# Splitting the last output tile of the final group into two column halves across TensorE, VectorE and the stores, with a shorter PE warm-up

A Trainium2 kernel in raw Bass, reviewed for correctness before it was run.

## The reference

~~~python
import numpy as np
import jax
import jax.numpy as jnp
def _softmax(x, axis=-1):
    return jax.nn.softmax(x, axis=axis)
def _gelu(x):
    return jax.nn.gelu(x, approximate=True)
def _silu(x):
    return jax.nn.silu(x)
def _sigmoid(x):
    return jax.nn.sigmoid(x)
def _layernorm(x, axis=-1, eps=1e-05):
    m = jnp.mean(x, axis=axis, keepdims=True)
    v = jnp.var(x, axis=axis, keepdims=True)
    return (x - m) / jnp.sqrt(v + eps)
def _scatter_add(tgt, idx, src, axis=0):
    return tgt.at[idx].add(src)
def _segment_sum(src, seg, n):
    return jax.ops.segment_sum(src, seg, n)
kernel_name = 'mk_adaln_ffn_d1_seqx_r4_022e07'
def setup_inputs(seed: int=0):
    np.random.seed(seed)
    _w = jnp.asarray
    def _rec_inputs():
        import jax
        import jax.numpy as jnp
        _rk = jax.random.key(seed)
        x = -8.015e-05 + 0.9999 * jax.random.normal(jax.random.fold_in(_rk, 1), (16, 256, 512), jnp.float32)
        _lenS = 256 - jax.random.randint(jax.random.fold_in(_rk, 7), (16,), 0, max(1, 256 // 4) + 1, jnp.int32)
        _lenS2 = 256 - jax.random.randint(jax.random.fold_in(_rk, 8), (16,), 0, max(1, 256 // 4) + 1, jnp.int32)
        cond_1024 = 0.00191187 + 0.999416 * jax.random.normal(jax.random.fold_in(_rk, 11), (16, 256), jnp.float32)
        return (x, cond_1024)
    x, cond_1024 = _rec_inputs()
    def _L0_cond_setup():
        import jax, jax.numpy as jnp
        import numpy as np
        B, N, V_DIM, Q_DIM = (64, 100, 512, 256)
        key = jax.random.key(seed)
        k1, k2, k3, k4 = jax.random.split(key, 4)
        v = jax.random.normal(k1, (B, N, V_DIM), dtype=jnp.float32)
        q = jax.random.normal(k2, (B, Q_DIM), dtype=jnp.float32)
        W3 = jax.random.normal(k3, (Q_DIM, V_DIM), dtype=jnp.float32) * (1.0 / np.sqrt(Q_DIM))
        b3 = jnp.zeros((V_DIM,), dtype=jnp.float32)
        W2 = jax.random.normal(k4, (V_DIM, V_DIM), dtype=jnp.float32) * (1.0 / np.sqrt(V_DIM))
        b2 = jnp.zeros((V_DIM,), dtype=jnp.float32)
        return {'v': v, 'q': q, 'W3': W3, 'b3': b3, 'W2': W2, 'b2': b2}
    _L0_cond_all = _L0_cond_setup()
    _L0_cond_in = {k: v for k, v in _L0_cond_all.items() if k in ('W3', 'b3', 'W2', 'b2')}
    del _L0_cond_all
    def _L0_ffn_setup():
        import jax, jax.numpy as jnp
        import numpy as np
        def ternary_quantize(t, threshold, scale):
            return jnp.where(t > threshold, scale, jnp.where(t < -threshold, -scale, 0.0)).astype(t.dtype)
        key = jax.random.key(seed)
        k1, k2, k3 = jax.random.split(key, 3)
        B, S, D = (4, 1024, 512)
        x = jax.random.normal(k1, (B, S, D), dtype=jnp.float32)
        weight = jax.random.normal(k2, (D, D), dtype=jnp.float32) * 0.02
        rram_variation = jax.random.normal(k3, (D, D), dtype=jnp.float32) * 0.05
        return {'x': x, 'weight': weight, 'rram_variation': rram_variation}
    _L0_ffn_all = _L0_ffn_setup()
    _L0_ffn_in = {k: v for k, v in _L0_ffn_all.items() if k in ('weight', 'rram_variation')}
    del _L0_ffn_all
    return {'x': x, 'cond_1024': cond_1024, 'L0_cond_W3': _L0_cond_in['W3'], 'L0_cond_b3': _L0_cond_in['b3'], 'L0_cond_W2': _L0_cond_in['W2'], 'L0_cond_b2': _L0_cond_in['b2'], 'L0_ffn_weight': _L0_ffn_in['weight'], 'L0_ffn_rram_variation': _L0_ffn_in['rram_variation']}
def reference(x, cond_1024, L0_cond_W3, L0_cond_b3, L0_cond_W2, L0_cond_b2, L0_ffn_weight, L0_ffn_rram_variation):
    import jax
    import jax.numpy as jnp
    def _L0_cond_ref(v, q, W3, b3, W2, b2):
        import jax, jax.numpy as jnp
        import numpy as np
        B, N, V_DIM, Q_DIM = (64, 100, 512, 256)
        q_emb = jax.nn.relu(q @ W3 + b3)
        n = v.shape[1]
        v_sum = jnp.sum(v, axis=1, keepdims=True)
        x = (n * v + v_sum) * q_emb[:, None, :]
        return jax.nn.relu(x @ W2 + b2)
    def _L0_ffn_ref(x, weight, rram_variation):
        import jax, jax.numpy as jnp
        import numpy as np
        def ternary_quantize(t, threshold, scale):
            return jnp.where(t > threshold, scale, jnp.where(t < -threshold, -scale, 0.0)).astype(t.dtype)
        TH_X, SC_X = (0.33, 0.5)
        TH_W, SC_W = (0.2, 0.6)
        x_q = ternary_quantize(x, TH_X, SC_X)
        w_q = ternary_quantize(weight, TH_W, SC_W)
        w_rram = w_q + rram_variation
        return jnp.einsum('bsd,od->bso', x_q, w_rram)
    x = x + _L0_ffn_ref(_L0_cond_ref(x, cond_1024, L0_cond_W3, L0_cond_b3, L0_cond_W2, L0_cond_b2), L0_ffn_weight, L0_ffn_rram_variation)
    return x
_drawn_inputs = setup_inputs
def setup_inputs(seed=0):
    import zlib
    import numpy as np
    out = dict(_drawn_inputs(seed))
    spreads = {'L0_cond_b3': (0.0, 0.1), 'L0_cond_b2': (0.0, 2.0)}
    factors = {}
    for name, (base, spread) in spreads.items():
        noise = np.random.default_rng([zlib.crc32(name.encode()), seed]).standard_normal(out[name].shape)
        drawn = base * np.exp(spread * noise) if base else spread * noise
        out[name] = jnp.asarray(drawn.astype(out[name].dtype))
    for name, factor in factors.items():
        out[name] = (out[name] * factor).astype(out[name].dtype)
    return out
~~~

## The kernel before

This version passed the check below.

~~~python
import concourse.bass as bass
from concourse import mybir
from contextlib import ExitStack
def adaln_ffn_kernel(
    nc: bass.Bass,
    x: bass.AP,
    cond: bass.AP,
    w3: bass.AP,
    b3: bass.AP,
    w2: bass.AP,
    b2: bass.AP,
    weight: bass.AP,
    rram: bass.AP,
    out: bass.AP,
):
    F32 = mybir.dt.float32
    F32R = mybir.dt.float32r
    ALU = mybir.AluOpType
    ACT = mybir.ActivationFunctionType
    AX = mybir.AxisListType
    B, N, D = x.shape
    C = cond.shape[1]
    P = 128
    BLK = 32
    QUADS = P // BLK
    KD = D // P
    KC = C // P
    GB = 2
    GT = GB * N
    GROUPS = B // GB
    TILES = GT // P
    NB = N // BLK
    FQ = D // QUADS
    CQ = C // QUADS
    OB = D // BLK
    DMA = 16
    WARM, WARM_2 = 11, 14
    TH_X, SC_X = 0.33, 0.5
    TH_W, SC_W = 0.2, 0.6
    x_rows = x.rearrange("b n d -> (b n) d")
    out_rows = out.rearrange("b n d -> (b n) d")
    x_split = x_rows.rearrange("(g n t) (q f) -> g q t n f", n=GB * NB, t=BLK, q=QUADS)
    x_tiles = x_rows.rearrange("(g c p) d -> g p c d", c=TILES, p=P)
    out_tiles = out_rows.rearrange("(g c p) d -> g c p d", c=TILES, p=P)
    w2_chunks = w2.rearrange("(p j) n -> p j n", j=KD)
    w3_chunks = w3.rearrange("(p j) n -> p j n", j=KC)
    b2_chunks = b2.rearrange("(p j) -> p j", j=KD)
    b3_chunks = b3.rearrange("(p j) -> p j", j=KD)
    weight_split = weight.rearrange("(n t) (q f) -> q t n f", t=BLK, q=QUADS)
    rram_split = rram.rearrange("(n t) (q f) -> q t n f", t=BLK, q=QUADS)
    ctx = ExitStack()
    with ctx:
        def sbuf(name, shape, dt=F32):
            return ctx.enter_context(nc.sbuf_tensor(name, shape, dt))
        def psum(name, shape):
            return ctx.enter_context(nc.psum_tensor(name, shape, F32))
        def sem(name):
            return ctx.enter_context(nc.semaphore(name))
        x_in = sbuf("x_in", [P, 2, GB * NB, FQ])
        x_res = sbuf("x_res", [P, 2, TILES, D])
        xT = sbuf("xT", [P, 2, KD, GT])
        hid = sbuf("hid", [P, 2, KD, GT], F32R)
        x_sum = sbuf("x_sum", [P, GB, KD])
        coef = sbuf("coef", [P, 2, GB, KD])
        q_scale = sbuf("q_scale", [P, B, KD])
        q_emb = sbuf("q_emb", [P, B, KD])
        cond_in = sbuf("cond_in", [BLK, C])
        qT = sbuf("qT", [P, KD, BLK])
        condT = sbuf("condT", [P, KC, BLK])
        b2_col = sbuf("b2_col", [P, KD])
        b3_col = sbuf("b3_col", [P, KD])
        w2_sb = sbuf("w2_sb", [P, KD, D])
        w3_sb = sbuf("w3_sb", [P, KC, D])
        w_in = sbuf("w_in", [P, OB, FQ])
        r_in = sbuf("r_in", [P, OB, FQ])
        w_low = sbuf("w_low", [P, OB, FQ])
        warm = sbuf("warm", [P, D], mybir.dt.bfloat16)
        act_warm = sbuf("act_warm", [1, 1])
        wT = sbuf("wT", [P, KD, D])
        wT_hi = sbuf("wT_hi", [P, KD, D], F32R)
        wT_lo = sbuf("wT_lo", [P, KD, D], F32R)
        hid_ps = [psum(f"hid_ps{m}", [P, GT]) for m in range(KD)]
        out_ps = [psum(f"out_ps{c}", [P, D]) for c in range(TILES)]
        q_ps = out_ps[0][0:BLK]
        def chunk_columns(w, m):
            return w.rearrange("p (c m) -> p m c", m=KD)[:, m]
        s_x_in = [sem(f"x_in_loaded{s}") for s in range(2)]
        s_x_res = [sem(f"x_res_loaded{s}") for s in range(2)]
        s_stored = [sem(f"stored{s}") for s in range(2)]
        s_x_first = sem("first_batch_loaded")
        s_cond_zero = sem("cond_zeroed")
        s_cond = sem("cond_loaded")
        s_b2 = sem("b2_loaded")
        s_b3 = sem("b3_loaded")
        s_w3 = sem("w3_loaded")
        s_w2 = [sem(f"w2_loaded{k}") for k in range(KD)]
        s_w = sem("weight_loaded")
        s_r = sem("rram_loaded")
        s_condT = sem("cond_transposed")
        s_q_ps = sem("q_product_ready")
        s_qT = sem("q_transposed")
        s_q = sem("q_ready")
        s_q_scale = sem("q_scaled")
        s_xT = sem("x_transposed")
        s_sum = sem("x_summed")
        s_coef = sem("coef_ready")
        s_xs = sem("x_scaled")
        s_hid_ps = sem("hidden_product_ready")
        s_hid = sem("hidden_ready")
        s_out_ps = sem("out_product_ready")
        s_out = sem("out_tile_ready")
        s_wstep = sem("weight_step_done")
        s_warm = sem("warm_zeroed")
        s_wT = sem("weight_transposed")
        s_whi = sem("weight_hi_ready")
        s_wlo = sem("weight_lo_ready")
        block = ctx.enter_context(nc.Block())
        @block.sync
        def _(sp):
            def load_x_in(t, s):
                for q in (0, 2, 1, 3):
                    sp.dma_start(x_in[q * BLK:(q + 1) * BLK, s], x_split[2 * t + s, q]).then_inc(s_x_in[s], DMA)
            def load_x_res(t, s):
                sp.dma_start(x_res[:, s], x_tiles[2 * t + s]).then_inc(s_x_res[s], DMA)
            def store(t, s):
                for c in range(TILES):
                    sp.wait_ge(s_out, TILES * (2 * t + s) + c + 1)
                    sp.dma_start(out_tiles[2 * t + s, c], x_res[:, s, c]).then_inc(s_stored[s], DMA)
            def reload_x_in(t, s):
                sp.wait_ge(s_xT, GB * (2 * (t - 1) + s + 1))
                load_x_in(t, s)
            def reload_x_res(t, s):
                sp.wait_ge(s_stored[s], DMA * TILES * t)
                load_x_res(t, s)
            sp.dma_start(w3_sb[:], w3_chunks).then_inc(s_w3, DMA)
            for b in range(GB):
                if b == 1:
                    for k in range(KD):
                        sp.dma_start(w2_sb[:, k], w2_chunks[:, k]).then_inc(s_w2[k], DMA)
                for q in (0, 2, 1, 3):
                    sp.dma_start(x_in[q * BLK:(q + 1) * BLK, 0, b * NB:(b + 1) * NB],
                                 x_split[0, q, :, b * NB:(b + 1) * NB]).then_inc(s_x_in[0] if b else s_x_first, DMA)
            load_x_in(0, 1)
            for q in range(QUADS):
                sp.dma_start(w_in[q * BLK:(q + 1) * BLK], weight_split[q]).then_inc(s_w, DMA)
            for q in range(QUADS):
                sp.dma_start(r_in[q * BLK:(q + 1) * BLK], rram_split[q]).then_inc(s_r, DMA)
            load_x_res(0, 0)
            reload_x_in(1, 0)
            load_x_res(0, 1)
            with sp.Fori(0, GROUPS // 2 - 2) as t:
                reload_x_in(t + 1, 1)
                store(t, 0)
                reload_x_res(t + 1, 0)
                reload_x_in(t + 2, 0)
                store(t, 1)
                reload_x_res(t + 1, 1)
            last = GROUPS // 2 - 1
            reload_x_in(last, 1)
            store(last - 1, 0)
            reload_x_res(last, 0)
            store(last - 1, 1)
            reload_x_res(last, 1)
            store(last, 0)
            store(last, 1)
            for s in range(2):
                sp.wait_ge(s_stored[s], DMA * TILES * GROUPS // 2)
        @block.gpsimd
        def _(pool):
            pool.dma_start(b3_col[:], b3_chunks).then_inc(s_b3, DMA)
            pool.dma_start(b2_col[:], b2_chunks).then_inc(s_b2, DMA)
        @block.scalar
        def _(act):
            act.wait_ge(s_cond_zero, 1)
            act.dma_start(cond_in[0:B], cond).then_inc(s_cond, DMA)
            act.wait_ge(s_warm, 1)
            nc.scalar.activation(act_warm[:], warm[0:1, 0:1], ACT.Relu)
            act.wait_ge(s_q, KD)
            nc.scalar.mul(q_scale[:], q_emb[:], float(N)).then_inc(s_q_scale, 1)
            act.wait_ge(s_q_scale, 1)
            def scale(t, s):
                for b in range(GB):
                    act.wait_ge(s_coef, GB * (2 * t + s) + b + 1)
                    for k in range(KD):
                        part = xT[:, s, k, b * N:(b + 1) * N]
                        nc.scalar.activation(part, part, ACT.Identity, bias=coef[:, s, b, k:k + 1],
                                             scale=q_scale[:, GB * (2 * t + s) + b, k:k + 1]).then_inc(s_xs, 1)
            scale(0, 0)
            scale(0, 1)
            act.wait_ge(s_wT, 1)
            nc.scalar.copy(wT_hi[:], wT[:]).then_inc(s_whi, 1)
            with act.Fori(0, GROUPS // 2 - 1) as t:
                scale(t + 1, 0)
                scale(t + 1, 1)
        @block.vector
        def _(dve):
            def embed():
                dve.wait_ge(s_q_ps, 1)
                for q in range(QUADS):
                    nc.vector.transpose(qT[q * BLK:(q + 1) * BLK],
                                        q_ps[:, q * FQ:(q + 1) * FQ].rearrange("p (r j) -> p j r", j=KD)
                                        ).then_inc(s_qT, 1)
                dve.wait_ge(s_b3, DMA)
                dve.wait_ge(s_qT, QUADS)
                for m in range(KD):
                    nc.vector.tensor_scalar(q_emb[:, :, m], qT[:, m, 0:B], b3_col[:, m:m + 1], 0.0,
                                            ALU.add, ALU.max).then_inc(s_q, 1)
            def prepare(t, s, recycled, first=False):
                for b in range(GB):
                    n = GB * (2 * t + s) + b
                    rows = slice(b * NB, (b + 1) * NB)
                    if first and b == 0:
                        dve.wait_ge(s_x_first, DMA * QUADS)
                    else:
                        dve.wait_ge(s_x_in[s], DMA * QUADS * (t + 1))
                    if recycled:
                        dve.wait_ge(s_hid_ps, KD * (2 * (t - 1) + s + 1))
                    nc.vector.transpose(
                        xT[:, s, :, b * N:(b + 1) * N].rearrange("p j (n t) -> p n j t", t=BLK),
                        x_in[:, s, rows].rearrange("p n (r j) -> p n j r", r=BLK)).then_inc(s_xT, 1)
                    dve.wait_ge(s_xT, n + 1)
                    nc.vector.tensor_reduce(x_sum[:, b], xT[:, s, :, b * N:(b + 1) * N],
                                            AX.X, ALU.add).then_inc(s_sum, 1)
                    dve.wait_ge(s_sum, n + 1)
                    if first and b == 0:
                        embed()
                        dve.wait_ge(s_q, KD)
                    nc.vector.tensor_tensor(coef[:, s, b], x_sum[:, b], q_emb[:, n], ALU.mult).then_inc(s_coef, 1)
            def quantize(t, s):
                for m in range(KD):
                    dve.wait_ge(s_hid_ps, KD * (2 * t + s) + m + 1)
                    nc.vector.tensor_scalar(hid[:, s, m], hid_ps[m][:], b2_col[:, m:m + 1], TH_X,
                                            ALU.add, ALU.is_gt).then_inc(s_hid, 1)
            def finish(t, s):
                dve.wait_ge(s_x_res[s], DMA * (t + 1))
                for c in range(TILES):
                    dve.wait_ge(s_out_ps, TILES * (2 * t + s) + c + 1)
                    nc.vector.scalar_tensor_tensor(x_res[:, s, c], out_ps[c][:], SC_X, x_res[:, s, c],
                                                   ALU.mult, ALU.add).then_inc(s_out, 1)
            nc.vector.memset(cond_in[:], 0.0).then_inc(s_cond_zero, 1)
            nc.vector.memset(warm[:], 0.0).then_inc(s_warm, 1)
            dve.wait_ge(s_cond, DMA)
            for q in range(QUADS):
                nc.vector.transpose(condT[q * BLK:(q + 1) * BLK],
                                    cond_in[:, q * CQ:(q + 1) * CQ].rearrange("p (r j) -> p j r", j=KC)
                                    ).then_inc(s_condT, 1)
            prepare(0, 0, False, first=True)
            prepare(0, 1, False)
            dve.wait_ge(s_w, QUADS * DMA)
            nc.vector.tensor_scalar(w_low[:], w_in[:], -TH_W, None, ALU.is_lt).then_inc(s_wstep, 1)
            dve.wait_ge(s_wstep, 1)
            nc.vector.scalar_tensor_tensor(w_in[:], w_in[:], TH_W, w_low[:],
                                           ALU.is_gt, ALU.subtract).then_inc(s_wstep, 1)
            dve.wait_ge(s_r, QUADS * DMA)
            dve.wait_ge(s_wstep, 2)
            nc.vector.scalar_tensor_tensor(w_in[:], w_in[:], SC_W, r_in[:],
                                           ALU.mult, ALU.add).then_inc(s_wstep, 1)
            dve.wait_ge(s_b2, DMA)
            quantize(0, 0)
            dve.wait_ge(s_wstep, 3)
            nc.vector.transpose(wT[:].rearrange("p j (n t) -> p n j t", t=BLK),
                                w_in[:].rearrange("p n (r j) -> p n j r", r=BLK)).then_inc(s_wT, 1)
            dve.wait_ge(s_whi, 1)
            nc.vector.tensor_tensor(wT_lo[:], wT[:], wT_hi[:].bitcast(F32), ALU.subtract).then_inc(s_wlo, 1)
            with dve.Fori(0, GROUPS // 2 - 1) as t:
                prepare(t + 1, 0, True)
                quantize(t, 1)
                finish(t, 0)
                prepare(t + 1, 1, True)
                quantize(t + 1, 0)
                finish(t, 1)
            last = GROUPS // 2 - 1
            quantize(last, 1)
            finish(last, 0)
            finish(last, 1)
        @block.tensor
        def _(pe):
            pe.wait_ge(s_warm, 1)
            for _ in range(WARM):
                nc.tensor.matmul(out_ps[TILES - 1][:], warm[:, 0:P], warm[:], start=True, stop=True)
            pe.wait_ge(s_condT, QUADS)
            pe.wait_ge(s_w3, DMA)
            for k in range(KC):
                mm = nc.tensor.matmul(q_ps, condT[:, k], w3_sb[:, k], start=(k == 0), stop=(k == KC - 1))
            mm.then_inc(s_q_ps, 1)
            for _ in range(WARM_2):
                nc.tensor.matmul(out_ps[TILES - 1][:], warm[:, 0:P], warm[:], start=True, stop=True)
            def hidden(t, s):
                pe.wait_ge(s_xs, GB * KD * (2 * t + s + 1))
                for m in range(KD):
                    pe.wait_ge(s_hid, KD * (2 * t + s - 1) + m + 1)
                    for k in range(KD):
                        mm = nc.tensor.matmul(hid_ps[m][:], chunk_columns(w2_sb[:, k], m), xT[:, s, k],
                                              start=(k == 0), stop=(k == KD - 1))
                    mm.then_inc(s_hid_ps, 1)
            def project(t, s, first):
                pe.wait_ge(s_hid, KD * (2 * t + s + 1))
                for c in range(TILES):
                    if not first:
                        pe.wait_ge(s_out, TILES * (2 * t + s - 1) + c + 1)
                    for k in range(KD):
                        for w in (wT_lo, wT_hi):
                            mm = nc.tensor.matmul(out_ps[c][:], hid[:, s, k, c * P:(c + 1) * P], w[:, k],
                                                  start=(k == 0 and w is wT_lo), stop=(k == KD - 1 and w is wT_hi))
                    mm.then_inc(s_out_ps, 1)
            for k in range(KD):
                pe.wait_ge(s_w2[k], DMA)
                pe.wait_ge(s_xs, k + 1)
                for m in range(KD):
                    nc.tensor.matmul(hid_ps[m][:, 0:N], chunk_columns(w2_sb[:, k], m), xT[:, 0, k, 0:N],
                                     start=(k == 0), stop=(k == KD - 1))
            pe.wait_ge(s_xs, 2 * KD)
            for m in range(KD):
                for k in range(KD):
                    mm = nc.tensor.matmul(hid_ps[m][:, N:GT], chunk_columns(w2_sb[:, k], m), xT[:, 0, k, N:GT],
                                          start=(k == 0), stop=(k == KD - 1))
                mm.then_inc(s_hid_ps, 1)
            hidden(0, 1)
            pe.wait_ge(s_wlo, 1)
            project(0, 0, True)
            with pe.Fori(0, GROUPS // 2 - 1) as t:
                hidden(t + 1, 0)
                project(t, 1, False)
                hidden(t + 1, 1)
                project(t + 1, 0, False)
            project(GROUPS // 2 - 1, 1, False)
_INS = ["x", "cond_1024", "L0_cond_W3", "L0_cond_b3", "L0_cond_W2", "L0_cond_b2", "L0_ffn_weight",
        "L0_ffn_rram_variation"]
def kernel(**inputs):
    import numpy as np
    import concourse.bacc as bacc
    from concourse import mybir as mb
    from concourse.bass_utils import run_bass_kernel_spmd
    nc = bacc.Bacc("TRN2", target_bir_lowering=False, num_devices=1)
    arrays, args = {}, []
    for name in _INS:
        a = np.ascontiguousarray(inputs[name])
        arrays[f"in_{name}"] = a
        args.append(nc.dram_tensor(f"in_{name}", a.shape, mb.dt.from_np(a.dtype), kind="ExternalInput").ap())
    shape = inputs["x"].shape
    args.append(nc.dram_tensor("out", shape, mb.dt.float32, kind="ExternalOutput").ap())
    adaln_ffn_kernel(nc, *args)
    r = run_bass_kernel_spmd(nc, [arrays], core_ids=[0])
    return r.results[0]["out"]
~~~

## The change

The change shortens the tail of the kernel. The last 128-row tile of the last group is projected, finished and stored as two 256-column halves, so VectorE can add the residual to the first half and SP can store it while TensorE still computes the second half. `project`, `finish` and `store` take a `tiles` argument that leaves the last tile out, and `LAST_COLS` drives the two halves on each engine. The first run of warm-up matmuls also drops from 11 to 8.

~~~diff
--- before.py
+++ after.py
@@ -33,9 +33,10 @@
     FQ = D // QUADS
     CQ = C // QUADS
     OB = D // BLK
     DMA = 16
-    WARM, WARM_2 = 11, 14
+    WARM, WARM_2 = 8, 14
+    LAST_COLS = (slice(0, D // 2), slice(D // 2, D))
     TH_X, SC_X = 0.33, 0.5
     TH_W, SC_W = 0.2, 0.6
     x_rows = x.rearrange("b n d -> (b n) d")
     out_rows = out.rearrange("b n d -> (b n) d")
@@ -121,10 +122,10 @@
                 for q in (0, 2, 1, 3):
                     sp.dma_start(x_in[q * BLK:(q + 1) * BLK, s], x_split[2 * t + s, q]).then_inc(s_x_in[s], DMA)
             def load_x_res(t, s):
                 sp.dma_start(x_res[:, s], x_tiles[2 * t + s]).then_inc(s_x_res[s], DMA)
-            def store(t, s):
-                for c in range(TILES):
+            def store(t, s, tiles=TILES):
+                for c in range(tiles):
                     sp.wait_ge(s_out, TILES * (2 * t + s) + c + 1)
                     sp.dma_start(out_tiles[2 * t + s, c], x_res[:, s, c]).then_inc(s_stored[s], DMA)
             def reload_x_in(t, s):
                 sp.wait_ge(s_xT, GB * (2 * (t - 1) + s + 1))
@@ -161,11 +162,15 @@
             reload_x_res(last, 0)
             store(last - 1, 1)
             reload_x_res(last, 1)
             store(last, 0)
-            store(last, 1)
-            for s in range(2):
-                sp.wait_ge(s_stored[s], DMA * TILES * GROUPS // 2)
+            store(last, 1, TILES - 1)
+            for h, cols in enumerate(LAST_COLS):
+                sp.wait_ge(s_out, TILES * GROUPS + h)
+                sp.dma_start(out_tiles[GROUPS - 1, TILES - 1, :, cols],
+                             x_res[:, 1, TILES - 1, cols]).then_inc(s_stored[1], DMA)
+            sp.wait_ge(s_stored[0], DMA * TILES * GROUPS // 2)
+            sp.wait_ge(s_stored[1], DMA * (TILES * GROUPS // 2 + 1))
         @block.gpsimd
         def _(pool):
             pool.dma_start(b3_col[:], b3_chunks).then_inc(s_b3, DMA)
             pool.dma_start(b2_col[:], b2_chunks).then_inc(s_b2, DMA)
@@ -230,11 +235,11 @@
                 for m in range(KD):
                     dve.wait_ge(s_hid_ps, KD * (2 * t + s) + m + 1)
                     nc.vector.tensor_scalar(hid[:, s, m], hid_ps[m][:], b2_col[:, m:m + 1], TH_X,
                                             ALU.add, ALU.is_gt).then_inc(s_hid, 1)
-            def finish(t, s):
+            def finish(t, s, tiles=TILES):
                 dve.wait_ge(s_x_res[s], DMA * (t + 1))
-                for c in range(TILES):
+                for c in range(tiles):
                     dve.wait_ge(s_out_ps, TILES * (2 * t + s) + c + 1)
                     nc.vector.scalar_tensor_tensor(x_res[:, s, c], out_ps[c][:], SC_X, x_res[:, s, c],
                                                    ALU.mult, ALU.add).then_inc(s_out, 1)
             nc.vector.memset(cond_in[:], 0.0).then_inc(s_cond_zero, 1)
@@ -271,9 +276,13 @@
                 finish(t, 1)
             last = GROUPS // 2 - 1
             quantize(last, 1)
             finish(last, 0)
-            finish(last, 1)
+            finish(last, 1, TILES - 1)
+            for h, cols in enumerate(LAST_COLS):
+                dve.wait_ge(s_out_ps, TILES * GROUPS + h)
+                nc.vector.scalar_tensor_tensor(x_res[:, 1, TILES - 1, cols], out_ps[TILES - 1][:, cols], SC_X,
+                                               x_res[:, 1, TILES - 1, cols], ALU.mult, ALU.add).then_inc(s_out, 1)
         @block.tensor
         def _(pe):
             pe.wait_ge(s_warm, 1)
             for _ in range(WARM):
@@ -292,18 +301,20 @@
                     for k in range(KD):
                         mm = nc.tensor.matmul(hid_ps[m][:], chunk_columns(w2_sb[:, k], m), xT[:, s, k],
                                               start=(k == 0), stop=(k == KD - 1))
                     mm.then_inc(s_hid_ps, 1)
-            def project(t, s, first):
+            def project_tile(s, c, cols=slice(0, D)):
+                for k in range(KD):
+                    for w in (wT_lo, wT_hi):
+                        mm = nc.tensor.matmul(out_ps[c][:, cols], hid[:, s, k, c * P:(c + 1) * P], w[:, k, cols],
+                                              start=(k == 0 and w is wT_lo), stop=(k == KD - 1 and w is wT_hi))
+                mm.then_inc(s_out_ps, 1)
+            def project(t, s, first, tiles=TILES):
                 pe.wait_ge(s_hid, KD * (2 * t + s + 1))
-                for c in range(TILES):
+                for c in range(tiles):
                     if not first:
                         pe.wait_ge(s_out, TILES * (2 * t + s - 1) + c + 1)
-                    for k in range(KD):
-                        for w in (wT_lo, wT_hi):
-                            mm = nc.tensor.matmul(out_ps[c][:], hid[:, s, k, c * P:(c + 1) * P], w[:, k],
-                                                  start=(k == 0 and w is wT_lo), stop=(k == KD - 1 and w is wT_hi))
-                    mm.then_inc(s_out_ps, 1)
+                    project_tile(s, c)
             for k in range(KD):
                 pe.wait_ge(s_w2[k], DMA)
                 pe.wait_ge(s_xs, k + 1)
                 for m in range(KD):
@@ -322,9 +333,12 @@
                 hidden(t + 1, 0)
                 project(t, 1, False)
                 hidden(t + 1, 1)
                 project(t + 1, 0, False)
-            project(GROUPS // 2 - 1, 1, False)
+            project(GROUPS // 2 - 1, 1, False, TILES - 1)
+            pe.wait_ge(s_out, TILES * (GROUPS - 1))
+            for cols in LAST_COLS:
+                project_tile(1, TILES - 1, cols)
 _INS = ["x", "cond_1024", "L0_cond_W3", "L0_cond_b3", "L0_cond_W2", "L0_cond_b2", "L0_ffn_weight",
         "L0_ffn_rram_variation"]
 def kernel(**inputs):
     import numpy as np
~~~

## The check

The check is the build for the chip, then a run in the instruction-level simulator with its race detector on. The run must end, and the outputs must be finite and agree with the reference within bounds. The ways it can end:

A. it passes
B. a data race: two accesses to the same memory (SBUF, PSUM or DRAM) that nothing orders, a PSUM bank conflict among them
C. a semaphore race: a wait that different increments can meet, or an increment or clear that is not ordered with a wait and can change what the wait sees
D. deadlock or hang: instructions wait on each other for ever, whether the build finds the cycle, the simulator stops, or the run times out
E. NaN or inf turns up in an output or on the way
F. wrong values: finite, but they differ from the reference by more than the check allows
G. a read of memory that was never written or still holds another tile's data, or an access out of bounds
H. the build refuses the kernel: no space, an operand or instruction that the hardware rules do not allow, or a check of the builder such as low-precision accumulation
I. the chip stops the program with an error

## The review, before the run

Constants: GROUPS = 8, TILES = 4, KD = 4, GT = 512. Each `hid_ps[m]` and `out_ps[c]` is `[128, 512]` fp32, which is 2 KiB per partition. The eight PSUM tensors therefore fill the eight banks, one tensor to a bank.

**Semaphore counts**
- `s_out_ps`: groups 0 to 6 give 28, three whole tiles of group 7 give 31, and the halves give 32 and 33. VectorE waits for `TILES * GROUPS + h`, which is 32 then 33. Safe.
- `s_out`: 28, then 31, 32 and 33. `store(last, 1, TILES - 1)` waits for 29 to 31 and the half stores wait for 32 and 33. Safe.
- PE reuse of `out_ps[3]`: `pe.wait_ge(s_out, TILES * (GROUPS - 1))` is 28, the value the old code used for c = 3. It covers VectorE's read of that bank for group 6. Safe.
- `s_stored[1]`: 15 whole stores and 2 halves make 17 × 16 = 272, matching `DMA * (TILES * GROUPS // 2 + 1)`. `s_stored[0]` stays at 256. Safe.
- No circular wait: the halves run PE to VectorE to SP. PE's last wait needs only group 6's finish, which VectorE runs right after `quantize(last, 1)`.

**SBUF and DRAM**
- `x_res[:, 1, 3, cols]`: VectorE writes the second half while the DMA may still read the first. The columns are disjoint, and each store waits for its own half. Safe.
- `finish(last, 1, TILES - 1)` still waits for `s_x_res[1]`, and that load covers tile 3. The `out_tiles` slices cover all 512 columns once.
- `hid`, `wT_lo` and `wT_hi` are complete before the halves run, through `s_hid` and the earlier `s_wlo`.

**Accumulation and numerics**
- Each half has its own start and stop across eight matmuls. The second half's start clears the written bits of the whole bank, but the first half has already stopped and its data stays. Values are safe.
- `WARM` = 8 changes only timing. The warm-up still starts with `start=True` and still waits for `s_warm`.

**Least trusted place: `out_ps[TILES - 1]` between the two halves**

PE runs `for cols in LAST_COLS: project_tile(1, TILES - 1, cols)` with no wait between the passes. The last matmul of pass 0 raises `s_out_ps` to 32. PE then starts at once on eight matmuls into `out_ps[3][:, 256:512]`.

That same increment releases VectorE, whose `scalar_tensor_tensor` reads `out_ps[TILES - 1][:, cols]` at columns 0:256. Nothing orders this read against the second pass. PE does not wait for `s_out` >= 32, and VectorE does not wait for 33 before its first read.

The columns are disjoint, but both ranges lie in one 2 KiB bank and both accesses cover all 128 partitions, hence all four quadrants. The Trainium skill's page "PSUM — Partial Sum Buffer" says a TensorE write and a VectorE access on one bank and quadrant collide even at disjoint columns. It says ordering must be by bank, not by address.

The overlap in time is real. Eight matmuls of 256 columns take at least about 8 × 107 ns ≈ 0.85 µs. The VectorE read takes about (120 + 256) / 0.96 ≈ 390 ns and begins soon after the semaphore. VectorE should be free by then: finishing tile 2 takes about 660 ns, less than the first pass.

The rest of the kernel avoids this pattern. Every other VectorE read of a PSUM bank waits for the last matmul into it, and PE waits for `s_out` or `s_hid` before writing it again. The initial split of `hid_ps` into `0:N` and `N:GT` has no reader between its passes. Putting the second half in an idle `hid_ps` bank, with VectorE reading it there, would keep the overlap legal.

The remaining route to a pass is a detector that compares byte ranges only.

Chances: A 20%, B 73%, C 1%, D 1%, E 0.5%, F 1.5%, G 1%, H 1.5%, I 0.5%.

Forecast: B

## The result

The version failed with a data race.

~~~text
PsumBankConflict: PSUM bank conflict (core 0): DVE READ(out_ps3) and the earlier PE WRITE(out_ps3) both use PSUM bank 7, partitions 0-31, and nothing orders them: the earlier instruction is PE instruction #432 and engine DVE is only synchronized with PE instructions through #424. Two engines may not access one 2048-byte PSUM bank within the same 32-partition quadrant at the same time, reads included and whether or not their bytes overlap (here partitions 0-127 on PE and 0-127 on DVE): the bank is one single-ported RAM per partition and the hardware does not arbitrate. On trn2 the NEFF runs to completion and NRT reports TRAINIUM_NC_ERROR_TYPE_PSUM_COLLISION (NRT_EXEC_COMPLETED_WITH_ERR, code 1004), a colliding read can return corrupted data and a colliding Activation or DVE write is mostly dropped; measured for every pairing of a PE write, an Activation read or write and a DVE read or write in one block, clean across quadrants and across banks. Order the two with a semaphore wait, or put them on different banks. (neuron-cc's scheduler fences such pairs, in a pass concourse does not run; Tile serializes the accesses to each PSUM bank.)
Prior Instruction I-1044 :  PE Matmult out=[dt.float32@out_ps3_set+256:[[512, 128], [1, 256]]] in=[dt.float32r@wT_hi_set+1792:[[2048, 128], [1, 256]], dt.float32r@hid_set+3968:[[4096, 128], [1, 128]]] start_tensor_calc=False stop_tensor_calc=True tile_size=(128, 128) tile_position=(0, 0)  update:S[out_product_ready]++1
Current Instruction I-697 : DVE TensorScalarPtr wait:S[out_product_ready]>=32 out=[dt.float32@x_res_set+3584:[[4096, 128], [1, 256]]] in=[dt.float32@out_ps3_set:[[512, 128], [1, 256]], 0.5, dt.float32@x_res_set+3584:[[4096, 128], [1, 256]]] op0=AluOpType.mult reverse0=False op1=AluOpType.add reverse1=False apply_transpose=False is_tensor_scalar_addr=False is_scalar_tensor_tensor=True is_tensor_tensor_scan=False negate_second_output=False  update:S[out_tile_ready]++1
~~~

## The repair

A later version passed the same check. Against the failing version:

~~~diff
--- before.py
+++ after.py
@@ -35,7 +35,6 @@
     OB = D // BLK
     DMA = 16
     WARM, WARM_2 = 8, 14
-    LAST_COLS = (slice(0, D // 2), slice(D // 2, D))
     TH_X, SC_X = 0.33, 0.5
     TH_W, SC_W = 0.2, 0.6
     x_rows = x.rearrange("b n d -> (b n) d")
@@ -83,6 +82,8 @@
         hid_ps = [psum(f"hid_ps{m}", [P, GT]) for m in range(KD)]
         out_ps = [psum(f"out_ps{c}", [P, D]) for c in range(TILES)]
         q_ps = out_ps[0][0:BLK]
+        LAST_COLS = (slice(0, D // 2), slice(D // 2, D))
+        LAST_BANKS = (out_ps[TILES - 1], hid_ps[0])
         def chunk_columns(w, m):
             return w.rearrange("p (c m) -> p m c", m=KD)[:, m]
         s_x_in = [sem(f"x_in_loaded{s}") for s in range(2)]
@@ -280,7 +281,7 @@
             finish(last, 1, TILES - 1)
             for h, cols in enumerate(LAST_COLS):
                 dve.wait_ge(s_out_ps, TILES * GROUPS + h)
-                nc.vector.scalar_tensor_tensor(x_res[:, 1, TILES - 1, cols], out_ps[TILES - 1][:, cols], SC_X,
+                nc.vector.scalar_tensor_tensor(x_res[:, 1, TILES - 1, cols], LAST_BANKS[h][:, cols], SC_X,
                                                x_res[:, 1, TILES - 1, cols], ALU.mult, ALU.add).then_inc(s_out, 1)
         @block.tensor
         def _(pe):
@@ -302,10 +303,10 @@
                         mm = nc.tensor.matmul(hid_ps[m][:], chunk_columns(w2_sb[:, k], m), xT[:, s, k],
                                               start=(k == 0), stop=(k == KD - 1))
                     mm.then_inc(s_hid_ps, 1)
-            def project_tile(s, c, cols=slice(0, D)):
+            def project_tile(s, c, bank, cols=slice(0, D)):
                 for k in range(KD):
                     for w in (wT_lo, wT_hi):
-                        mm = nc.tensor.matmul(out_ps[c][:, cols], hid[:, s, k, c * P:(c + 1) * P], w[:, k, cols],
+                        mm = nc.tensor.matmul(bank[:, cols], hid[:, s, k, c * P:(c + 1) * P], w[:, k, cols],
                                               start=(k == 0 and w is wT_lo), stop=(k == KD - 1 and w is wT_hi))
                 mm.then_inc(s_out_ps, 1)
             def project(t, s, first, tiles=TILES):
@@ -313,7 +314,7 @@
                 for c in range(tiles):
                     if not first:
                         pe.wait_ge(s_out, TILES * (2 * t + s - 1) + c + 1)
-                    project_tile(s, c)
+                    project_tile(s, c, out_ps[c])
             for k in range(KD):
                 pe.wait_ge(s_w2[k], DMA)
                 pe.wait_ge(s_xs, k + 1)
@@ -336,8 +337,8 @@
                 project(t + 1, 0, False)
             project(GROUPS // 2 - 1, 1, False, TILES - 1)
             pe.wait_ge(s_out, TILES * (GROUPS - 1))
-            for cols in LAST_COLS:
-                project_tile(1, TILES - 1, cols)
+            for bank, cols in zip(LAST_BANKS, LAST_COLS):
+                project_tile(1, TILES - 1, bank, cols)
 _INS = ["x", "cond_1024", "L0_cond_W3", "L0_cond_b3", "L0_cond_W2", "L0_cond_b2", "L0_ffn_weight",
         "L0_ffn_rram_variation"]
 def kernel(**inputs):
~~~

## Which parts matter

Each of these was run through the same check:

- only the part of the repair at lines 86 to 86 (from `def chunk_columns(w, m):`) of the failing version: failed with a data race, as before
- only the part of the repair at lines 316 to 316 (from `project_tile(s, c)`) of the failing version: was refused by the build ("ValueError: Slice must be None, int, slice, DynSlice, or RuntimeValue /   line 285, in adaln_ffn_kernel: @block.tensor /   line 331, in _: project(0, 0, True)")
- the repair without its part at lines 38 to 38 (from `LAST_COLS = (slice(0, D // 2), slice(D // 2, D))`) of the failing version: passed the check
- the repair without its part at lines 283 to 283 (from `nc.vector.scalar_tensor_tensor(x_res[:, 1, TILES - 1, cols], out_ps[TI`) of the failing version: gave wrong values ("output 0 (16, 256, 512): relative error 4.679e-02 (under 2e-2 is asked for); farthest at (15, 234, 315): -1.8241208791732788 for -0.006917238235473633")
- the repair without its part at lines 305 to 308 (from `def project_tile(s, c, cols=slice(0, D)):`) of the failing version: was refused by the build ("ValueError: Slice must be None, int, slice, DynSlice, or RuntimeValue /   line 286, in adaln_ffn_kernel: @block.tensor /   line 332, in _: project(0, 0, True)")

## Why

The fault lies in the end of the TensorE block and the matching end of the VectorE block. PE runs `for cols in LAST_COLS: project_tile(1, TILES - 1, cols)`, and both passes write `out_ps[TILES - 1]`, first columns 0:256 and then 256:512. VectorE waits with `dve.wait_ge(s_out_ps, TILES * GROUPS + h)` and reads `out_ps[TILES - 1][:, cols]`.

Groups 0 to 6 give `s_out_ps` 28 increments, and three whole tiles of group 7 bring it to 31. The last matmul of the first pass makes it 32. That releases VectorE's first read, but PE has no wait between the passes and goes straight on. The first read is therefore ordered after the first pass and against nothing in the second.

The message shows this. The current instruction carries `wait:S[out_product_ready]>=32` and reads `out_ps3_set` from offset 0, 256 columns wide. The prior one writes `out_ps3_set+256` from `wT_hi_set+1792`, which is k = 3 (3 × 512) plus 256. Its `hid_set+3968` is s = 1, k = 3, c = 3 (2048 + 1536 + 384). It is the last matmul of the second pass. The gap from #424 to #432 matches the eight matmuls of one pass. The columns are disjoint, but a `[128, 512]` fp32 tensor is exactly one bank, and both accesses cover all 128 partitions.

The repair sets `LAST_BANKS = (out_ps[TILES - 1], hid_ps[0])`. The second half is multiplied into `hid_ps[0]` and VectorE reads it there through `LAST_BANKS[h][:, cols]`. While VectorE reads `out_ps[3]`, PE writes another bank.

`hid_ps[0]` is free by then. VectorE's last earlier read of it is in `quantize(last, 1)`, and `project` for the last group waits for `s_hid` at 32, which comes after that. VectorE reads the new half only after `s_out_ps` reaches 33. This is a cure, since the two engines no longer meet in one bank without an order between them.

The part runs agree:
- The definitions at line 86 alone leave the race.
- The repair without its part at line 283 gives wrong values. VectorE then reads columns 256:512 of `out_ps[3]`, where group 6's tile 3 still lies. The farthest point (15, 234, 315) fits: batch 15 is in group 7, its row in the group is 490, which is tile 3, and column 315 is in the second half.
- The call at line 316 alone, and the repair without lines 305 to 308, are refused by the build. The caller and the signature of `project_tile` then disagree, and a tensor lands in the `cols` slot.
- Removing the old `LAST_COLS` line is tidying: the repair passes without that part.

The final `zip` loop was not tested apart. The semaphore counts, the split stores and `WARM` = 8 stand unchanged in the passing version, so they are not at fault.

A `pe.wait_ge(s_out, TILES * GROUPS)` between the passes would also order the pair at the cost of the overlap (not run). The evidence does not settle whether the two accesses overlapped in simulated time. The message reports a missing order and calls the matmul the earlier instruction.

## On a chip

It can do harm whenever the read and the second pass overlap in time: the run can end with status 1004 and the read can return wrong data, near the edge of the overlap even without that status. This rests on the Trainium skill's page "PSUM — Partial Sum Buffer", which reports such collisions even at disjoint columns of one bank and quadrant, and on the tool message; this kernel was not shown running on a chip.

## The review in hindsight

The review was right, and the tool named the place it trusted least. The deciding step was "Nothing orders this read against the second pass", joined to the remark that both column ranges lie in one 2 KiB bank across all four quadrants. It counted `s_out_ps` to 32 and 33, so it could see which wait released the read and that the eight later matmuls were not covered. Its proposed remedy, an idle `hid_ps` bank read there by VectorE, is the one that passed.

One step is weaker than it sounds. "The overlap in time is real" rests on estimated durations, and no run shows that overlap. The verdict did not need it, because the detector objects to the missing order.

## What to carry to other kernels

When one PSUM tile is split so that one engine drains the first part while TensorE fills the second, compare banks and quadrants rather than columns. Disjoint columns of one 2 KiB bank in a shared quadrant still need an order between the two engines; otherwise the second part has to go to another bank or to other quadrants. Before borrowing an idle bank, find the wait that covers its last reader, and move both the writer and the reader: moving only the writer here left finite but stale values.
